# A change to a kernel

A Trainium2 kernel in Tile. Each change is traced through the code before it is run; then its result is given, and at the end why.

## The kernel

This version passes the check below. Parts that the changes do not touch are left out, as marked.

~~~python
from contextlib import ExitStack
import concourse.bass as bass
import concourse.tile as tile
from concourse import mybir
from concourse.masks import make_identity
from concourse._compat import with_exitstack
F32 = mybir.dt.float32
F32R = mybir.dt.float32r
BF16 = mybir.dt.bfloat16
I32 = mybir.dt.int32
AF = mybir.ActivationFunctionType
OP = mybir.AluOpType
AX = mybir.AxisListType
ENG = mybir.EngineType
PSUM = bass.MemoryType.PSUM
DRAM = bass.MemoryType.DRAM
P = 128
T = 4
Q = 19
STEP = 25
BIG = 4096
CAP = 64
EPS = 1e-5
LOWEST = -3.4028234663852886e38
def bcast_rows(ap, n):
    return bass.AP(tensor=ap.tensor, offset=ap.offset, ap=[[0, P], [1, n]])
@with_exitstack
def tile_gps_layer(ctx: ExitStack, tc: tile.TileContext, a, out):
    nc = tc.nc
    x, src, dst = a["x"], a["src"], a["dst"]
    N, D = x.shape
    E = src.shape[0]
    F = a["W0_0"].shape[1]
    NE, _, FE = a["W1e"].shape
    DC, FC, EC = D // P, F // P, FE // P
    H = 8
    DK = D // H
    NB = -(-(N + 1) // P)
    NGRP = -(-NB // T)
    J = NB + 1
    SPAN = NB * P + P
    TILES = (2 * N) // P + NE
    BLANK = NE * SPAN
    NOWHERE, NONE = 2 ** 13, 2 ** 16
    W = D + 1
    GW = (0, W)
    def rows_of(b):
        return min(P, N - b * P)
    def blocks(g):
        return range(g * T, min(NB, g * T + T))
    def load_rows(tiles, bs, queue):
        whole = [b for b in bs if rows_of(b) == P]
        if whole:
            queue.dma_start(
                tiles[:, :len(whole)],
                x[whole[0] * P:(whole[-1] + 1) * P, :].rearrange("(t p) d -> p t d", p=P))
        for i, b in enumerate(bs):
            if (r := rows_of(b)) < P:
                nc.vector.memset(tiles[:, i], 0.0)
                if r > 0:
                    queue.dma_start(tiles[:r, i], x[b * P:b * P + r, :])
    const = ctx.enter_context(tc.tile_pool(name="const", bufs=1))
    dram = ctx.enter_context(tc.tile_pool(name="dram", bufs=1, space=DRAM))
    xnT_d = dram.tile([P, DC, NB * P], F32, name="xnT_d")
    btab = dram.tile([NB * P, D], F32, name="btab")
    rdeg_d = dram.tile([NB * P], F32, name="rdeg_d")
    adjd = dram.tile([NGRP, P, NB, T * P], BF16, name="adjd")
    b1row = dram.tile([NE * FE], F32, name="b1row")
    ybuf = dram.tile([TILES * P, D], F32, name="ybuf")
    tab = dram.tile([NB * P, W], F32, name="tab")
    corr = dram.tile([(NB + 1) * P, W], F32, name="corr")
    ident = const.tile([P, P], F32, name="ident")
    make_identity(nc, ident)
    ones = const.tile([P, P], F32, name="ones")
    nc.vector.memset(ones, 1.0)
    onesb = const.tile([P, P], BF16, name="onesb")
    nc.vector.memset(onesb, 1.0)
    eps = const.tile([P, 1], F32, name="eps")
    nc.vector.memset(eps, EPS)
    jmp = const.tile([P, P], I32, name="jmp")
    nc.gpsimd.iota(jmp, pattern=[[1, P]], base=0, channel_multiplier=-1)
    after = const.tile([P, P], BF16, name="after")
    nc.vector.tensor_scalar(after, jmp, 0.0, None, op0=OP.is_gt)
    before = const.tile([P, P], F32, name="before")
    nc.vector.tensor_scalar(before, jmp, 0.0, None, op0=OP.is_lt)
    spool_ctx = tc.tile_pool(name="sent", bufs=1, side="right")
    spool = spool_ctx.__enter__()
    sent = spool.tile([P, NB, 2, D], F32R, name="sent")
    ppool_ctx = tc.tile_pool(name="place", bufs=1, side="right")
    ppool = ppool_ctx.__enter__()
    iota_i = ppool.tile([P, P], I32, name="iota_i")
    nc.gpsimd.iota(iota_i, pattern=[[1, P]], base=0, channel_multiplier=0)
    iota1 = ppool.tile([P, P], BF16, name="iota1")
    nc.vector.tensor_scalar(iota1, iota_i, 1.0, None, op0=OP.add)
    place = ppool.tile([P, NB, J, 2], BF16, name="place")
    iota2 = ppool.tile([P, P, 2], BF16, name="iota2")
    nc.vector.tensor_copy(iota2, iota1[:, :, None].to_broadcast([P, P, 2]))
    deg = const.tile([P, NB], F32, name="deg")
    rdeg = const.tile([P, NB], F32, name="rdeg")
    misfit = const.tile([1, 1], I32, name="misfit")
    wmix = const.tile([P, DC, D], F32, name="wmix")
    bsumb = const.tile([P, D], F32, name="bsumb")
    with ExitStack() as p1:
        w1 = p1.enter_context(tc.tile_pool(name="wmix", bufs=1))
        pr = p1.enter_context(tc.tile_pool(name="pr", bufs=3, space=PSUM))
        pl_ = p1.enter_context(tc.tile_pool(name="pl", bufs=2, space=PSUM))
        pt1 = p1.enter_context(tc.tile_pool(name="pt1", bufs=2, space=PSUM))
        pgm = p1.enter_context(tc.tile_pool(name="pgm", bufs=1, space=PSUM))
        NP = -(-NB // 2)
        full = max(d for d in range(1, P + 1) if E % d == 0)
        PER = E // full
        CS = PER // STEP
        with ExitStack() as samples:
            sp = samples.enter_context(tc.tile_pool(name="samples", bufs=1))
            dsts = sp.tile([P, PER], I32, name="dsts")
            nc.sync.dma_start(dsts[:full], dst.rearrange("(p k) -> p k", k=PER))
            smf = sp.tile([P, CS], F32, name="smf")
            nc.vector.tensor_copy(smf[:full], dsts[:full].rearrange("p (c s) -> p c s", s=STEP)[:, :, 0])
            edge_i = sp.tile([P, NB], I32, name="edge_i")
            nc.gpsimd.iota(edge_i, pattern=[[P, NB]], base=0, channel_multiplier=0)
            edge = sp.tile([P, NB], F32, name="edge")
            nc.vector.tensor_copy(edge, edge_i)
            less = sp.tile([P, NB, CS], F32, name="less")
            nc.vector.tensor_tensor(less[:full], smf[:full, None, :].to_broadcast([full, NB, CS]),
                                    edge[:full, :, None].to_broadcast([full, NB, CS]), op=OP.is_lt)
            cnt = sp.tile([P, NB], F32, name="cnt")
            nc.vector.tensor_reduce(cnt[:full], less[:full], AX.X, OP.add)
            pb = pt1.tile([P, 512], F32, name="tp")
            nc.tensor.matmul(pb[:1, :NB], ones[:full, :1], cnt[:full], start=True, stop=True)
            begin_f = sp.tile([1, NB], F32, name="begin_f")
            nc.vector.tensor_scalar(begin_f, pb[:1, :NB], -1.0, float(STEP), op0=OP.add, op1=OP.mult)
            begin = w1.tile([1, NB], I32, name="begin")
            nc.vector.tensor_scalar(begin, begin_f, 0.0, float(E - Q * P), op0=OP.max, op1=OP.min)
            row_i = sp.tile([P, NP, Q, 2], I32, name="row_i")
            nc.gpsimd.iota(row_i, pattern=[[2, NP], [0, Q], [1, 2]], base=0, channel_multiplier=0)
            row = w1.tile([P, NP, Q, 2], BF16, name="row")
            nc.vector.tensor_copy(row, row_i)
            bsum = bsumb[:1]
            rowb = sp.tile([1, 3, D], F32, name="rowb")
# ... lines 140 to 142 left out
        wk = p1.enter_context(tc.tile_pool(name="work1", bufs=2))
        sm = p1.enter_context(tc.tile_pool(name="small", bufs=2))
        jdx_i = w1.tile([P, J, 2], I32, name="jdx_i")
        nc.gpsimd.iota(jdx_i, pattern=[[1, J], [0, 2]], base=64, channel_multiplier=0)
        jdx = w1.tile([P, J, 2], BF16, name="jdx")
        nc.vector.tensor_copy(jdx, jdx_i)
        mark = w1.tile([P, P], BF16, name="mark")
        nc.vector.tensor_scalar(mark, jmp, 0.0, float(BIG), op0=OP.is_equal, op1=OP.mult)
        nc.vector.tensor_add(mark, mark, after)
        wkv = w1.tile([P, DC, 2 * D], F32, name="wkv")
        nc.scalar.dma_start(wkv, a["WkvT"].rearrange("(c p) f -> p c f", p=P))
        bkv = w1.tile([1, 2 * D], F32, name="bkv")
        nc.scalar.dma_start(bkv, a["bkv"].rearrange("(o f) -> o f", o=1))
        wq = w1.tile([P, DC, D], F32, name="wq")
        nc.scalar.dma_start(wq, a["Wq"].rearrange("(c p) f -> p c f", p=P))
        wfc = w1.tile([P, DC, D], F32, name="wfc")
        nc.scalar.dma_start(wfc, a["WfcT"].rearrange("(c p) f -> p c f", p=P))
        bq = w1.tile([P, DC], F32, name="bq")
        nc.scalar.dma_start(bq, a["bq"])
        XB = 2
        xns = [w1.tile([P, T, W], F32, name=f"xn{k}") for k in range(XB)]
        for xn in xns:
            nc.vector.memset(xn[:, :, D:], 1.0)
        fits = w1.tile([P, NP, Q, 2], BF16, name="fits")
        gram = pgm.tile([P, 512], F32, name="gram")
# ... lines 168 to 170 left out
        eds = w1.tile([P, NP, 2, 2, Q], I32, name="eds")
        if NB % 2:
            nc.vector.memset(eds[:, NP - 1, :, 1], 0)
        p1.enter_context(tc.manual_schedule(engines={ENG.PE, ENG.DVE, ENG.Activation, ENG.SP}))
        def load_nodes(g):
            load_rows(xns[g % XB][:, :, :D], blocks(g), nc.sync)
        def nodes(g):
# ... lines 178 to 180 left out
            st = wk.tile([P, T, nc.vector.BN_STATS_DIM], F32, name="st")
            mv = wk.tile([P, T, nc.vector.BN_AGGR_DIM], F32, name="mv")
# ... lines 183 to 188 left out
            sd = wk.tile([P, T], F32, name="sd")
            rs = wk.tile([P, T], F32, name="rs")
            off = wk.tile([P, T], F32, name="off")
# ... lines 192 to 205 left out
            xnT = wk.tile([P, DC, T * P], F32, name="xnT", bufs=1)
            for c in range(DC):
                tp = pt1.tile([P, T * P], F32, name="tp")
# ... lines 209 to 226 left out
        def load_edges(n):
            for _, w in zip(range(n), windows):
                at = nc.sync.value_load(begin[0:1, w:w + 1], min_val=0, max_val=E - Q * P)
                for k, e in enumerate((dst, src)):
                    nc.sync.dma_start(eds[:, w // 2, k, w % 2],
                                      e[bass.ds(at, Q * P)].rearrange("(p q) -> p q", q=Q))
        PB, PK = 2, 4
        NBAT = -(-NP // PB)
        facts, hots, ranks = {}, {}, {}
        def pairs(b, size):
            return slice(b * size, min(NP, b * size + size))
        def edges(k):
# ... lines 239 to 241 left out
            tmp = sm.tile([P, PK, 2, 2, Q], I32, name="tmp", bufs=1)
            blk = sm.tile([P, PK, 2, Q, 2], BF16, name="blk", bufs=1)
            loc = sm.tile([P, PK, 2, Q, 2], BF16, name="loc", bufs=1)
# ... lines 245 to 251 left out
            def flat(t):
                return t.rearrange("p a q r -> p a (q r)")
            def tile_(name, dt=BF16, **kw):
                return flat(sm.tile([P, PK, Q, 2], dt, name=name, **kw)[:, :n])
# ... lines 256 to 273 left out
            key = sm.tile([P, PK, Q, 2], BF16, name="key")
# ... lines 275 to 277 left out
            pay = sm.tile([P, PK, 2, Q, 2], BF16, name="pay")
# ... lines 279 to 286 left out
        def of_batch(b):
            k, i = divmod(b, PK // PB)
            n = min(PB, NP - b * PB)
            key, pay, *rest = facts[k]
            s = slice(i * PB, i * PB + n)
            return n, key[:, s], pay[:, s], *(t[:, s] for t in rest)
        QS = [(q, min(Q, q + 4)) for q in range(0, Q, 4)]
        def rank_of(b, m):
            hot, sofar = hots[b]
            i, (q0, q1) = m // len(QS), QS[m % len(QS)]
            pp = pr.tile([P, 4, J * 2], F32, name="rk")
# ... lines 298 to 308 left out
        def count(b):
            n, key, *_ = of_batch(b)
            hot = wk.tile([P, PB, Q, J, 2], BF16, name="hot")
# ... lines 312 to 317 left out
            sofar = wk.tile([P, PB, Q // 2, J * 2], BF16, name="sofar")
# ... lines 319 to 327 left out
        def assign(b):
            n, key, pay, mask, own, base = of_batch(b)
            hot, _ = hots[b]
            rank = sm.tile([P, PB, Q, 2], F32, name="rank")
# ... lines 332 to 337 left out
            def flat(t):
                return t.rearrange("p a q r -> p a (q r)")
            rk = flat(rank[:, :n])
            room = sm.tile([P, PB, Q, 2], F32, name="room")
# ... lines 342 to 349 left out
            slot = sm.tile([P, PB, Q, 2], BF16, name="slot")
            nc.vector.tensor_mul(flat(slot[:, :n]), rk, flat(fit))
            yield
            for i in range(n):
                routes = []
                for q0, q1 in QS:
                    nq = q1 - q0
                    route = wk.tile([P, 4, P, 2], BF16, name="route", bufs=7)
# ... lines 358 to 363 left out
                for q0, q1 in ((0, 8), (8, Q)):
                    carry = wk.tile([P, Q - 8, 2, J, 2], BF16, name="carry", bufs=3)
# ... lines 366 to 372 left out
                pl = pl_.tile([P, 2, 2, J], F32, name="rt")
# ... lines 374 to 391 left out
        def mixing():
# ... lines 393 to 405 left out
            tp = pt1.tile([P, 512], F32, name="tp")
# ... lines 407 to 410 left out
            tp = pt1.tile([P, 512], F32, name="tp")
# ... lines 412 to 416 left out
            for i in range(DC):
                pm = pt1.tile([P, 512], F32, name="tp")
# ... lines 419 to 423 left out
            pm = pt1.tile([P, 512], F32, name="tp")
# ... lines 425 to 436 left out
            for c in range(DC):
                cs = slice(c * P, (c + 1) * P)
                vs = slice(D + c * P, D + (c + 1) * P)
                pm = pt1.tile([P, 512], F32, name="tp")
# ... lines 441 to 443 left out
                nc.tensor.matmul(pm[:, :P], plain[:, vs], bkv[:, cs], start=False, stop=False)
                nc.tensor.matmul(pm[:, :P], bkv[:, vs], biased[:, cs], start=False, stop=True)
                for h in range(P // DK):
                    s = slice(h * DK, (h + 1) * DK)
# ... lines 448 to 450 left out
            for c in range(DC):
                pm = pt1.tile([P, 512], F32, name="tp")
                nc.tensor.matmul(pm[:, :D], vk[:, c, :], wfc[:, c, :], start=True, stop=True)
                nc.scalar.copy(m1[:, c, :], pm[:, :D])
                yield
            yield
            for i in range(DC):
                pm = pt1.tile([P, 512], F32, name="tp")
# ... lines 459 to 463 left out
            pm = pt1.tile([P, 512], F32, name="tp")
# ... lines 465 to 471 left out
            pm = pt1.tile([P, 512], F32, name="tp")
            nc.tensor.matmul(pm[:, :D], ones[:1, :], bsum, start=True, stop=True)
            nc.scalar.copy(bsumb, pm[:, :D])
        def chained(*parts):
            for part in parts:
                yield from part
        EARLY = 2
# ... lines 479 to 488 left out
        load_edges(PK * 2)
        left = chained(*(nodes(g) for g in range(EARLY, NGRP)), mixing())
        per_round = -(-(NGRP - EARLY) * 26 // max(1, NBAT - 2))
        for b in range(NBAT):
            ahead_ = count(b + 1) if b + 1 < NBAT else iter(())
            k = b // (PK // PB) + 1
            more = edges(k) if b % (PK // PB) == 0 and k * PK < NP else iter(())
            next(ahead_, None)
            next(more, None)
# ... lines 498 to 511 left out
        kept = w1.tile([P, 1], F32, name="kept")
        nc.vector.tensor_reduce(kept, fits.rearrange("p a q r -> p (a q r)"), AX.X, OP.add)
        pm = pt1.tile([P, 512], F32, name="tp")
        nc.tensor.matmul(pm[:1, :1], ones[:, :1], kept, start=True, stop=True)
        nc.vector.tensor_scalar(misfit, pm[:1, :1], float(E), None, op0=OP.not_equal)
    wpool_ctx = tc.tile_pool(name="wgnn", bufs=1)
    wpool = wpool_ctx.__enter__()
    weights = {}
    for name in ("W0_0", "W1_0", "W0_1", "W1_1"):
        k, f = a[name].shape
        weights[name] = wpool.tile([P, k // P, f], F32, name="w" + name)
        nc.gpsimd.dma_start(weights[name], a[name].rearrange("(c p) f -> p c f", p=P))
    bh2 = wpool.tile([P, 2, FC], F32, name="bh2")
    nc.gpsimd.dma_start(bh2, a["bh"])
    bh = wpool.tile([P, FC], F32, name="bh")
    nc.gpsimd.tensor_add(bh, bh2[:, 0], bh2[:, 1])
    apool_ctx = tc.tile_pool(name="agg", bufs=1)
    apool = apool_ctx.__enter__()
    aggT = apool.tile([P, DC, NB * P], F32, name="aggT")
    degp = apool.tile([P, NB, NGRP], F32, name="degp")
    def products(pg, sums, adj, g, j):
        n = len(blocks(g))
        if j == 0:
            sums[g] = [pg.tile([P, T * P], F32, name=f"sum{c}") for c in range(DC)]
        for c in range(DC):
            for k in range(2):
                nc.tensor.matmul(sums[g][c][:, :n * P], sent[:, j, k, c * P:(c + 1) * P],
                                 adj[:, :n * P], start=(j == 0 and k == 0),
                                 stop=(j == NB - 1 and k == 1))
    steps = [(g, j) for g in range(NGRP) for j in range(NB)]
    def aggregate():
        with ExitStack() as s:
            hp = s.enter_context(tc.tile_pool(name="hots", bufs=4))
            ap = s.enter_context(tc.tile_pool(name="adj", bufs=4))
            pa = s.enter_context(tc.tile_pool(name="pa", bufs=4, space=PSUM))
            pg = s.enter_context(tc.tile_pool(name="pg", bufs=2, space=PSUM))
            s.enter_context(tc.manual_schedule(engines={ENG.PE, ENG.DVE, ENG.Activation}))
            hots, adjs, sums = {}, {}, {}
            def one_hots(t):
                g, j = steps[t]
                bs = blocks(g)
                n = len(bs)
                def compared(m, v0):
                    oh = hp.tile([P, m, P, 2], BF16, name=f"oh{m}")
                    nc.vector.tensor_tensor(
                        oh, iota2[:, None].to_broadcast([P, m, P, 2]),
                        place[:, j, v0:v0 + m, None, :].to_broadcast([P, m, P, 2]), op=OP.is_equal)
                    return oh
                hots[t] = (compared(n, bs[0]), compared(1, NB) if j in bs else None)
            def adjacency(t):
                g, j = steps[t]
                n = len(blocks(g))
                pt = pa.tile([P, T * P], F32, name="pt")
                oh, rest = hots.pop(t)
                for k, i in enumerate(blocks(g)):
                    cols = pt[:, k * P:(k + 1) * P]
                    if i == j:
                        todo = [(o, r) for o in (oh[:, k], rest[:, 0]) for r in range(2)]
                    else:
                        todo = [(oh[:, k], int(j > i))]
                    for m, (o, r) in enumerate(todo):
                        nc.tensor.matmul(cols, o[:, :, r], o[:, :, 1 - r], start=(m == 0),
                                         stop=(m + 1 == len(todo)))
                adj = ap.tile([P, T * P], F32R, name="adj")
                nc.scalar.activation(adj[:, :n * P], pt[:, :n * P], AF.Copy,
                                     accum_out=degp[:, j, g:g + 1])
                adjs[t] = adj
            def keep(t):
                g, j = steps[t]
                n = len(blocks(g))
                kept = ap.tile([P, T * P], BF16, name="kept")
                nc.vector.tensor_copy(kept[:, :n * P], adjs[t][:, :n * P].bitcast(F32))
                nc.sync.dma_start(adjd[g, :, j, :n * P], kept[:, :n * P])
            AH, AB = 3, 2
            for t in range(len(steps) + AH):
                if t < len(steps):
                    one_hots(t)
                if 0 <= t - AH + AB < len(steps):
                    adjacency(t - AH + AB)
                if t >= AH:
                    g, j = steps[t - AH]
                    keep(t - AH)
                    products(pg, sums, adjs.pop(t - AH), g, j)
                    if j == NB - 1:
                        n = len(blocks(g))
                        cols = slice(g * T * P, (g * T + n) * P)
                        nc.vector.tensor_copy(aggT[:, 0, cols], sums[g][0][:, :n * P])
                        nc.scalar.copy(aggT[:, 1, cols], sums[g][1][:, :n * P])
    def aggregate_any(first_conv):
        CE = E // P
        with tc.If(nc.values_load(misfit[0:1, 0:1], min_val=0, max_val=1) == 1), ExitStack() as s:
            wk = s.enter_context(tc.tile_pool(name="any", bufs=1))
            pp = s.enter_context(tc.tile_pool(name="pany", bufs=1, space=PSUM))
            zero = wk.tile([P, W], F32, name="zero")
            nc.vector.memset(zero, 0.0)
            for b in range(NB + 1):
                nc.sync.dma_start(corr[b * P:(b + 1) * P, :], zero)
            for b in range(NB):
                v = wk.tile([P, W], F32, name="v")
# ... lines 611 to 613 left out
                if r > 0:
                    nc.vector.tensor_add(v[:r, :D], sent[:r, b, 0].bitcast(F32),
                                         sent[:r, b, 1].bitcast(F32))
                nc.sync.dma_start(tab[b * P:(b + 1) * P, :], v)
            spare = wk.tile([P, 1], F32, name="spare")
            sp_i = wk.tile([P, 1], I32, name="sp_i")
            nc.gpsimd.iota(sp_i, pattern=[[0, 1]], base=NB * P, channel_multiplier=1)
            nc.vector.tensor_copy(spare, sp_i)
            def column(load):
                for k in range(2):
                    ix = wk.tile([P, 2], I32, name="ix")
                    load(ix, k)
                    rowsv = wk.tile([P, W], F32, name="rowsv")
                    nc.gpsimd.indirect_dma_start(
                        out=rowsv, out_offset=None, in_=tab,
                        in_offset=bass.IndirectOffsetOnAxis(ap=ix[:, 1:2], axis=0))
                    to = wk.tile([P, 1], F32, name="to")
                    nc.vector.tensor_copy(to, ix[:, 0:1])
                    dg = wk.tile([P, P], F32, name="dg")
                    nc.vector.tensor_scalar(dg, ident, to, None, op0=OP.mult)
                    pt = pp.tile([P, P], F32, name="pt")
                    nc.tensor.matmul(pt, ones, dg, start=True, stop=True)
                    same = wk.tile([P, P], F32, name="same")
                    nc.vector.tensor_scalar(same, pt, to, None, op0=OP.is_equal)
                    pm = pp.tile([P, W], F32, name="pm")
                    nc.tensor.matmul(pm, same, rowsv, start=True, stop=True)
                    earlier = wk.tile([P, P], F32, name="earlier")
                    nc.vector.tensor_mul(earlier, same, before)
                    seen = wk.tile([P, 1], F32, name="seen")
                    nc.vector.tensor_reduce(seen, earlier, AX.X, OP.max)
                    at = wk.tile([P, 1], F32, name="at")
# ... lines 645 to 647 left out
                    at_i = wk.tile([P, 1], I32, name="at_i")
                    nc.vector.tensor_copy(at_i, at)
                    cur = wk.tile([P, W], F32, name="cur")
                    nc.gpsimd.indirect_dma_start(
                        out=cur, out_offset=None, in_=corr,
                        in_offset=bass.IndirectOffsetOnAxis(ap=at_i, axis=0))
                    nc.vector.tensor_add(cur, cur, pm)
                    nc.gpsimd.indirect_dma_start(
                        out=corr, out_offset=bass.IndirectOffsetOnAxis(ap=at_i, axis=0),
                        in_=cur, in_offset=None)
            def full_column(c):
                def load(ix, k):
                    for m, e in enumerate((dst, src) if k == 0 else (src, dst)):
                        nc.sync.dma_start(ix[:, m:m + 1],
                                          e[bass.ds(c * P, P)].rearrange("(p o) -> p o", o=1))
                return load
            with tc.For_i(0, CE, 1) as c:
                column(full_column(c))
            if E % P:
                def load(ix, k):
                    nc.vector.memset(ix, N)
                    for m, e in enumerate((dst, src) if k == 0 else (src, dst)):
                        nc.sync.dma_start(ix[:E % P, m:m + 1],
                                          e[CE * P:].rearrange("(p o) -> p o", o=1))
                column(load)
            for b in range(NB):
                v = wk.tile([P, W], F32, name="v2")
                nc.sync.dma_start(v, corr[b * P:(b + 1) * P, :])
                if first_conv:
                    for c in range(DC):
                        pt = pp.tile([P, P], F32, name="pt")
# ... lines 679 to 681 left out
                else:
                    base = wk.tile([P, D], F32, name="base")
                    nc.sync.dma_start(base, btab[b * P:(b + 1) * P, :])
                    nc.vector.scalar_tensor_tensor(base, v[:, :D], rdeg[:, b:b + 1], base,
                                                   op0=OP.mult, op1=OP.add)
                    nc.sync.dma_start(btab[b * P:(b + 1) * P, :], base)
            if not first_conv:
                nc.vector.memset(rdeg, 0.0)
    aggregate()
    nc.vector.tensor_reduce(deg, degp, AX.X, OP.add)
    aggregate_any(True)
    ppool_ctx.__exit__(None, None, None)
    JL = 7
    lp_ctx = tc.tile_pool(name="reload", bufs=2, side="right")
    lp = lp_ctx.__enter__()
    loaded = {}
    def reload(t):
        g, j = steps[t]
        n = len(blocks(g))
        many = lp.tile([P, JL, T * P], BF16, name="many")
        nc.sync.dma_start(many[:, :, :n * P], adjd[g, :, j:j + JL, :n * P])
        loaded[g, j] = many
    with ExitStack() as p2:
        wk = p2.enter_context(tc.tile_pool(name="work2", bufs=2))
        ph = p2.enter_context(tc.tile_pool(name="ph", bufs=4, space=PSUM))
        py = p2.enter_context(tc.tile_pool(name="py", bufs=2, space=PSUM))
        p2.enter_context(tc.manual_schedule(engines={ENG.PE, ENG.DVE, ENG.Activation, ENG.SP}))
        w = weights
        loads = {}
        def load_group(g):
            bs = blocks(g)
            cols = slice(bs[0] * P, (bs[-1] + 1) * P)
            xnT = wk.tile([P, DC, T * P], F32, name="xnT2")
            nc.sync.dma_start(xnT[:, :, :len(bs) * P], xnT_d[:, :, cols])
            loads[g] = xnT
        load_group(0)
        nc.vector.tensor_scalar(rdeg, deg, 1.0, None, op0=OP.max)
        nc.vector.reciprocal(rdeg, rdeg)
        pd = py.tile([P, 512], F32, name="pz")
        nc.tensor.transpose(pd[:NB, :P], rdeg, ident)
        rdT = wk.tile([P, T * P], F32, name="hT0", bufs=1)[:NB, :P]
        nc.vector.tensor_copy(rdT, pd[:NB, :P])
        nc.sync.dma_start(rdeg_d.rearrange("(b p) -> b p", p=P), rdT)
        for g in range(NGRP):
            bs = blocks(g)
            n = len(bs)
            cols = slice(bs[0] * P, (bs[-1] + 1) * P)
            xnT = loads.pop(g)
            rd = wk.tile([P, T * P], F32, name="rd", bufs=1)
            nc.sync.dma_start(rd[:, :n * P], bcast_rows(rdeg_d[cols], n * P))
            bt = wk.tile([P, T, D], F32, name="bt", bufs=1)
            load_rows(bt, bs, nc.sync)
            if g + 1 < NGRP:
                load_group(g + 1)
            pm = [ph.tile([P, 512], F32, name="mm") for _ in range(FC)]
            for f in range(FC):
                for c in range(DC):
                    nc.tensor.matmul(pm[f][:, :n * P], w["W0_0"][:, c, f * P:(f + 1) * P],
                                     xnT[:, c, :n * P], start=(c == 0), stop=False)
            for c in range(DC):
# ... lines 742 to 744 left out
            hT = [wk.tile([P, T * P], F32, name=f"hT{f}", bufs=1) for f in range(FC)]
            for f in range(FC):
                for c in range(DC):
                    nc.tensor.matmul(pm[f][:, :n * P], w["W1_0"][:, c, f * P:(f + 1) * P],
                                     aggT[:, c, cols], start=False, stop=(c == DC - 1))
                nc.scalar.activation(hT[f][:, :n * P], pm[f][:, :n * P], AF.Relu, bias=bh[:, f:f + 1])
            for i, b in enumerate(bs):
                ts = slice(i * P, (i + 1) * P)
                pb = py.tile([P, 512], F32, name="pb")
# ... lines 754 to 756 left out
                for f in range(FC):
                    nc.tensor.matmul(pb[:, :D], hT[f][:, ts], w["W0_1"][:, f, :], start=False,
                                     stop=(f == FC - 1))
                nc.vector.tensor_add(bt[:, i], bt[:, i], pb[:, :D])
                pz = py.tile([P, 512], F32, name="pz")
                for f in range(FC):
                    nc.tensor.matmul(pz[:, :D], hT[f][:, ts], w["W1_1"][:, f, :], start=(f == 0),
                                     stop=(f == FC - 1))
                nc.scalar.copy(sent[:, b, 0], pz[:, :D])
                nc.vector.tensor_sub(sent[:, b, 1], pz[:, :D], sent[:, b, 0].bitcast(F32))
            nc.sync.dma_start(btab[cols, :].rearrange("(t p) d -> p t d", p=P), bt[:, :n])
            if g == 1:
                for t in range(0, 2 * JL, JL):
# ... lines 770 to 773 left out
    WT, OTHER, SUM, SD, MEAN, R = range(D, D + 6)
    lists = dram.tile([BLANK + P, R], F32, name="lists")
    sync = mybir.DependencyInfo(mybir.DependencyClass.Sync, mybir.DependencyReason.DATA)
    gc = ctx.enter_context(tc.tile_pool(name="gate", bufs=1))
    wg = gc.tile([P, DC, NE], F32, name="wg")
    nc.sync.dma_start(wg, a["Wg"].rearrange("(c p) e -> p c e", p=P))
    bg2 = gc.tile([P, 2, NE], F32, name="bg2")
    nc.sync.dma_start(bg2, bcast_rows(a["bgate"], 2 * NE).rearrange("p (k e) -> p k e", e=NE))
    bg = gc.tile([P, NE], F32, name="bg")
    nc.vector.tensor_add(bg, bg2[:, 0], bg2[:, 1])
    first = gc.tile([P, T, NE], F32, name="first")
    for e in range(NE):
        nc.vector.memset(first[:, :, e], float(NE - e))
    lowest = gc.tile([P, T, NE], F32, name="lowest")
    nc.vector.memset(lowest, LOWEST)
    home_i = gc.tile([P, NE], I32, name="home_i")
    nc.gpsimd.iota(home_i, pattern=[[SPAN, NE]], base=0, channel_multiplier=0)
    home = gc.tile([P, NE], F32, name="home")
    nc.vector.tensor_copy(home, home_i)
    tok_i = gc.tile([P, NB], I32, name="tok_i")
    nc.gpsimd.iota(tok_i, pattern=[[P, NB]], base=0, channel_multiplier=1)
    tok = gc.tile([P, NB], F32, name="tok")
    nc.vector.tensor_copy(tok, tok_i)
    blank = gc.tile([P, R], F32, name="blank")
    nc.vector.memset(blank, 0.0)
    nc.vector.memset(blank[:, OTHER:OTHER + 1], float(NONE))
    nc.vector.memset(blank[:, SUM:SUM + 1], float(NOWHERE))
    nc.sync.dma_start(lists[BLANK:, :], blank)
    ahead = gc.tile([P, NB + 1, NE], BF16, name="ahead")
    nc.vector.memset(ahead[:, 0], 0.0)
    plan = gc.tile([1, 2, P], I32, name="plan")
    ends = gc.tile([1, NE], I32, name="ends")
    shift = gc.tile([P, NE], F32, name="shift")
    we1 = ctx.enter_context(tc.tile_pool(name="wexp1", bufs=1))
    w1e = we1.tile([P, NE, DC, FE], F32, name="w1e")
    b1c = we1.tile([P, NE, FE], F32, name="b1c")
    listed = []
    with ExitStack() as p3:
        wk = p3.enter_context(tc.tile_pool(name="work3", bufs=2))
        ap = p3.enter_context(tc.tile_pool(name="adj2", bufs=5))
        pg = p3.enter_context(tc.tile_pool(name="pg2", bufs=2, space=PSUM))
        ps = p3.enter_context(tc.tile_pool(name="ps3", bufs=2, space=PSUM))
        py = p3.enter_context(tc.tile_pool(name="py3", bufs=2, space=PSUM))
        p3.enter_context(tc.manual_schedule(engines={ENG.PE, ENG.DVE, ENG.Activation}))
        adjs, sums = {}, {}
        def widen(t):
            g, j = steps[t]
            n = len(blocks(g))
            adj = ap.tile([P, T * P], F32R, name="adj2")
            from_ = loaded[g, j - j % JL][:, j % JL, :n * P]
            if t % 2:
                nc.scalar.copy(adj[:, :n * P], from_)
            else:
                nc.vector.tensor_copy(adj[:, :n * P], from_)
            adjs[t] = adj
        def gate(g):
            bs = blocks(g)
            n = len(bs)
            bt = wk.tile([P, T, D], F32, name="bt3")
            nc.sync.dma_start(
                bt[:, :n], btab[bs[0] * P:(bs[-1] + 1) * P, :].rearrange("(t p) d -> p t d", p=P))
            agT = wk.tile([P, DC, T * P], F32, name="agT", bufs=1)
            nc.vector.tensor_copy(agT[:, 0, :n * P], sums[g][0][:, :n * P])
            nc.scalar.copy(agT[:, 1, :n * P], sums[g][1][:, :n * P])
            yield
            yield
            st = wk.tile([P, T, nc.vector.BN_STATS_DIM], F32, name="st3")
            mv = wk.tile([P, T, nc.vector.BN_AGGR_DIM], F32, name="mv3")
            sd = wk.tile([P, T], F32, name="sd3")
            rs = wk.tile([P, T], F32, name="rs3")
            for i, b in enumerate(bs):
                pt = py.tile([P, 512], F32, name="py")
# ... lines 846 to 857 left out
            rows = wk.tile([P, T, 2, R], F32, name="rows", bufs=1)
            for i in range(n):
                nc.vector.tensor_scalar(rows[:, i, 0, :D], bt[:, i], mv[:, i, 0:1], rs[:, i:i + 1],
                                        op0=OP.subtract, op1=OP.mult)
                yield
            nc.gpsimd.tensor_copy(rows[:, :n, 1, :D], rows[:, :n, 0, :D])
            nc.gpsimd.tensor_copy(rows[:, :n, :, SD], sd[:, :n, None].to_broadcast([P, n, 2]))
            nc.gpsimd.tensor_copy(rows[:, :n, :, MEAN], mv[:, :n, 0:1].to_broadcast([P, n, 2]))
            yield
            yT = wk.tile([P, DC, T * P], F32, name="yT", bufs=1)
            for c in range(DC):
                tp = ps.tile([P, T * P], F32, name="tp")
# ... lines 870 to 875 left out
            lg = wk.tile([P, T, NE], F32, name="lg")
            pl = py.tile([P, 512], F32, name="py")
# ... lines 878 to 884 left out
            top = wk.tile([P, 2, T], F32, name="top")
            rank = wk.tile([P, 2, T], F32, name="rank")
            pick = wk.tile([P, 2, T, NE], F32, name="pick")
            l2 = wk.tile([P, T, NE], F32, name="l2")
            nc.vector.tensor_copy(l2[:, :n], lg[:, :n])
            for k in range(2):
# ... lines 891 to 894 left out
                yield
                nc.vector.tensor_mul(pk, pk, first[:, :n])
                nc.vector.tensor_reduce(rank[:, k, :n], pk, AX.X, OP.max)
                yield
                nc.vector.tensor_tensor(pk, first[:, :n],
                                        rank[:, k, :n, None].to_broadcast([P, n, NE]),
                                        op=OP.is_equal)
# ... lines 902 to 904 left out
            gw = wk.tile([P, 2, T], F32, name="gw")
            ex = wk.tile([P, T], F32, name="ex")
            nc.vector.tensor_sub(ex[:, :n], top[:, 1, :n], top[:, 0, :n])
            nc.scalar.activation(ex[:, :n], ex[:, :n], AF.Exp)
            both = wk.tile([P, T, NE], BF16, name="both")
            nc.vector.tensor_add(both[:, :n], pick[:, 0, :n], pick[:, 1, :n])
            yield
            for i, b in enumerate(bs):
                if (r := rows_of(b)) < P:
                    nc.vector.memset(both[:, i], 0.0)
# ... lines 915 to 918 left out
            pr = py.tile([P, 512], F32, name="py")
            nc.tensor.matmul(pr[:, :n * NE], after, both[:, :n].rearrange("p t e -> p (t e)"),
                             start=True, stop=False)
            nc.tensor.matmul(pr[:, :n * NE], onesb,
                             ahead[:, bs[0]:bs[-1] + 1].rearrange("p t e -> p (t e)"),
                             start=False, stop=True)
            nc.vector.tensor_scalar(gw[:, 0, :n], ex[:, :n], 1.0, None, op0=OP.add)
            nc.vector.reciprocal(gw[:, 0, :n], gw[:, 0, :n])
# ... lines 927 to 930 left out
            at = wk.tile([P, T, NE], F32, name="at")
            nc.vector.tensor_tensor(at[:, :n], pr[:, :n * NE].rearrange("p (t e) -> p t e", e=NE),
                                    home[:, None, :].to_broadcast([P, n, NE]), op=OP.add)
            place_f = wk.tile([P, 2, T], F32, name="place_f")
            place_i = wk.tile([P, 2, T], I32, name="place_i")
# ... lines 936 to 941 left out
            late = wk.tile([P, 2, T], F32, name="late")
# ... lines 943 to 946 left out
            for k in range(2):
                nc.vector.scalar_tensor_tensor(rows[:, :n, k, SUM], late[:, k, :n], float(NOWHERE),
                                               tok[:, bs[0]:bs[-1] + 1], op0=OP.mult, op1=OP.add)
                nc.vector.scalar_tensor_tensor(rows[:, :n, k, OTHER], late[:, k, :n], float(NONE),
                                               place_f[:, 1 - k, :n], op0=OP.mult, op1=OP.add)
                yield
            for i, b in enumerate(bs):
                r = rows_of(b)
                if r <= 0:
                    continue
                for k in range(2):
                    st_ = nc.gpsimd.indirect_dma_start(
                        out=lists,
                        out_offset=bass.IndirectOffsetOnAxis(ap=place_i[:r, k, i:i + 1], axis=0),
                        in_=rows[:r, i, k], in_offset=None)
                    tc.declare_no_dep(st_.ins, group="lists", reason="every row has its own place")
                    tc.add_to_no_dep_group("lists", st_.ins)
                    listed.append(st_)
            if g < NE:
                nc.gpsimd.dma_start(w1e[:, g], a["W1e"][g].rearrange("(c p) f -> p c f", p=P))
            elif g == NE:
                nc.gpsimd.dma_start(b1c.rearrange("p e f -> p (e f)"), bcast_rows(b1row, NE * FE))
        AH = 4
        running = iter(())
        for t in range(len(steps) + AH):
            if t < len(steps):
                if steps[t][1] % JL == 0 and steps[t] not in loaded:
                    reload(t)
                widen(t)
            next(running, None)
            if t >= AH:
                g, j = steps[t - AH]
                products(pg, sums, adjs.pop(t - AH), g, j)
                if j == NB - 1:
# ... lines 981 to 985 left out
        pn = py.tile([P, 512], F32, name="py")
        nc.tensor.matmul(pn[:, :NE], onesb, ahead[:, NB], start=True, stop=True)
        nc.vector.tensor_add(ends, pn[:1, :NE], home[:1])
        for e in range(NE):
# ... lines 990 to 994 left out
        til_i = wk.tile([P, NE], I32, name="til_i")
        nc.vector.tensor_scalar(til_i, pn[:, :NE], float(P - 1), None, op0=OP.add)
        nc.vector.tensor_scalar(til_i, til_i, 7, None, op0=OP.logical_shift_right)
        per = wk.tile([P, 2, NE], F32, name="per")
        nc.vector.memset(per[:, 0], 1.0)
        nc.vector.tensor_copy(per[:, 1], til_i)
        upto = wk.tile([P, NE], F32, name="upto")
# ... lines 1002 to 1005 left out
        past = wk.tile([P, NE], F32, name="past")
        nc.vector.tensor_scalar(past, upto, tok[:, 0:1], None, op0=OP.is_le)
        nc.vector.tensor_mul(per, per, past[:, None, :].to_broadcast([P, 2, NE]))
        of = wk.tile([P, 2], F32, name="of")
        nc.vector.tensor_reduce(of, per, AX.X, OP.add)
        spec = wk.tile([P, 2], F32, name="spec")
# ... lines 1012 to 1017 left out
        diag = wk.tile([P, 2, P], F32, name="diag", bufs=1)
        nc.vector.tensor_tensor(diag, ident[:, None, :].to_broadcast([P, 2, P]),
                                spec[:, :, None].to_broadcast([P, 2, P]), op=OP.mult)
        pd = py.tile([P, 512], F32, name="py")
        nc.tensor.matmul(pd[:1, :2 * P], ones[:, :1], diag.rearrange("p k t -> p (k t)"), start=True,
                         stop=True)
        nc.vector.tensor_copy(plan.rearrange("o k t -> o (k t)"), pd[:1, :2 * P])
    lp_ctx.__exit__(None, None, None)
    spool_ctx.__exit__(None, None, None)
    we = ctx.enter_context(tc.tile_pool(name="wexp", bufs=1, side="right"))
    w2e = we.tile([P, NE, EC, D], F32, name="w2e")
    for e in range(NE):
        nc.sync.dma_start(w2e[:, e], a["W2e"][e].rearrange("(c p) d -> p c d", p=P))
    b2c = we.tile([P, NE, D], F32, name="b2c")
    nc.sync.dma_start(b2c.rearrange("p e d -> p (e d)"), bcast_rows(a["b2e"], NE * D))
    with ExitStack() as p4:
        wk = p4.enter_context(tc.tile_pool(name="work4", bufs=4))
        pt4 = p4.enter_context(tc.tile_pool(name="pt4", bufs=2, space=PSUM))
        ph4 = p4.enter_context(tc.tile_pool(name="ph4", bufs=2, space=PSUM))
        po4 = p4.enter_context(tc.tile_pool(name="po4", bufs=2, space=PSUM))
        p4.enter_context(tc.manual_schedule(
            engines={ENG.PE, ENG.DVE, ENG.Activation, ENG.SP, ENG.Pool}))
        tiles, pre, hid, yTs, whose, outs = {}, {}, {}, {}, {}, {}
        gots = [wk.tile([P, D], F32, name=f"got{k}", bufs=1) for k in range(4)]
        for got in gots:
            nc.vector.memset(got, 0.0)
        def load(t):
            at = nc.sync.value_load(plan[0:1, 1, t:t + 1], min_val=0, max_val=BLANK)
            row = wk.tile([P, R], F32, name="row", bufs=9)
            ld = nc.sync.dma_start(row, lists[bass.ds(at, P), :])
            for st in listed:
                tc.add_manual_dep(ld.ins, st.ins.name, sync, reason="lists are complete")
            tiles[t] = row
        def turn(t):
            row = tiles[t]
            tp = pt4.tile([P, DC, P], F32, name="tp4")
            for c in range(DC):
                nc.tensor.transpose(tp[:, c], row[:, c * P:(c + 1) * P], ident)
            yT = wk.tile([P, DC, P], F32, name="yT4")
            nc.scalar.copy(yT, tp)
            yTs[t] = yT
        def up(t):
            yT = yTs.pop(t)
            e, e2 = (q.value_load(plan[0:1, 0, t:t + 1], min_val=0, max_val=NE - 1)
                     for q in (nc.tensor, nc.vector))
            whose[t] = e, e2
            pm = ph4.tile([P, FE], F32, name="pm4")
            for c in range(DC):
                nc.tensor.matmul(pm, yT[:, c], w1e[:, bass.ds(e, 1), c, :].rearrange("p o f -> p (o f)"),
                                 start=(c == 0), stop=(c == DC - 1))
            hb = wk.tile([P, FE], F32, name="hb")
            nc.vector.tensor_add(hb, pm, b1c[:, bass.ds(e2, 1), :].rearrange("p o f -> p (o f)"))
            pre[t] = hb
        def hidden(t):
            hb = pre.pop(t)
            tp = ph4.tile([P, EC, P], F32, name="th4")
            for f in range(EC):
                nc.tensor.transpose(tp[:, f], hb[:, f * P:(f + 1) * P], ident)
            hT = wk.tile([P, EC, P], F32, name="hT4")
            nc.scalar.activation(hT, tp, AF.Relu)
            hid[t] = hT
        def down(t):
            hT, row = hid.pop(t), tiles[t]
            e, e2 = whose.pop(t)
            po = po4.tile([P, D], F32, name="po4")
            for f in range(EC):
                nc.tensor.matmul(po, hT[:, f], w2e[:, bass.ds(e, 1), f, :].rearrange("p o d -> p (o d)"),
                                 start=(f == 0), stop=(f == EC - 1))
            res = wk.tile([P, D], F32, name="res", bufs=5)
            nc.vector.tensor_add(res, po, b2c[:, bass.ds(e2, 1), :].rearrange("p o d -> p (o d)"))
            nc.scalar.mul(res, res, row[:, WT:WT + 1])
            st = nc.sync.dma_start(ybuf[t * P:(t + 1) * P, :], res)
            if t >= 2:
                tc.declare_no_dep(st.ins, group="gathers", reason="they read rows of lists before")
            over = wk.tile([P, NE], F32, name="over")
            nc.vector.tensor_scalar(over, home, row[:, OTHER:OTHER + 1], None, op0=OP.is_le)
            nc.vector.tensor_mul(over, over, shift)
            by = wk.tile([P, 2], F32, name="by")
            nc.vector.tensor_reduce(by[:, 0:1], over, AX.X, OP.add)
            nc.vector.memset(by[:, 1:], 0.0)
            at = wk.tile([P, 2], I32, name="at", bufs=6)
            nc.vector.tensor_add(at, row[:, OTHER:SUM + 1], by)
            outs[t] = res, at
        def gather(t):
            ga = nc.gpsimd.indirect_dma_start(
                out=gots[t % 4], out_offset=None, in_=ybuf,
                in_offset=bass.IndirectOffsetOnAxis(ap=outs[t][1][:, 0:1], axis=0),
                bounds_check=TILES * P - 1, oob_is_err=False)
            tc.add_to_no_dep_group("gathers", ga.ins)
        def total(t):
            res, at = outs.pop(t)
            row = tiles.pop(t)
            both = wk.tile([P, D], F32, name="both")
# ... lines 1111 to 1138 left out
def kernel(**inputs):
# ... lines 1140 to 1143 left out
    def by_partition(b):
        return b.reshape(*b.shape[:-1], -1, P)
# ... lines 1146 to 1162 left out
    a = {k[3:-5]: nc.dram_tensor(k, x.shape, mybir.dt.from_np(x.dtype), kind="ExternalInput").ap()
         for k, x in arrays.items()}
    out = nc.dram_tensor("out_0_dram", v["x"].shape, F32, kind="ExternalOutput").ap()
# ... lines 1166 to 1170 left out
~~~

## The check

Each version is built for the chip and then run in the instruction-level simulator with its race detector on. The run must end, and the outputs must be finite and agree with the reference within bounds. A version can fail by a data race, a semaphore race, a deadlock, NaN or inf, wrong values, a read of memory that it has not written, or a refusal by the build. The simulator fills memory that was never written with NaN and refuses most reads of bytes that still belong to an earlier tile. Tile gives a tile its slot at its first write; tiles of one tag take their slots in the order in which the code first writes them, while other ready work may be reordered; a deadlock over slots is found when the kernel is built. The race detector takes semaphore waits and drains, with what follows from them, as order. Queue order serves between TensorE's matmuls and transposes, except in the row-tile case below; on another engine it does not order a compute instruction's write after an earlier compute instruction's read, whatever the distance. It also counts as data races, when nothing orders them, two engines on one PSUM bank and 32-partition quadrant, reads included; two matmuls from different row tiles of one tiling mode into one bank and quadrant; and two Pool instructions in which different Q7 cores both read or both write the same 16 partitions, the cores being counted from each operand's start partition. A wait on an engine's compute instruction covers its earlier compute instructions. Most reads of SBUF or PSUM bytes last written under another tensor's name are refused, padding included.

## Change 1, to the kernel above

~~~diff
--- before.py
+++ after.py
@@ -517,10 +517,12 @@
     wpool_ctx = tc.tile_pool(name="wgnn", bufs=1)
     wpool = wpool_ctx.__enter__()
     weights = {}
-    for name in ("W0_0", "W1_0", "W0_1", "W1_1"):
-        k, f = a[name].shape
-        weights[name] = wpool.tile([P, k // P, f], F32, name="w" + name)
-        nc.gpsimd.dma_start(weights[name], a[name].rearrange("(c p) f -> p c f", p=P))
+    def load_weights(pool, queue, *names):
+        for name in names:
+            k, f = a[name].shape
+            weights[name] = pool.tile([P, k // P, f], F32, name="w" + name)
+            queue.dma_start(weights[name], a[name].rearrange("(c p) f -> p c f", p=P))
+    load_weights(wpool, nc.gpsimd, "W0_0", "W1_0")
     bh2 = wpool.tile([P, 2, FC], F32, name="bh2")
     nc.gpsimd.dma_start(bh2, a["bh"])
     bh = wpool.tile([P, FC], F32, name="bh")
@@ -529,26 +531,38 @@
     apool = apool_ctx.__enter__()
     aggT = apool.tile([P, DC, NB * P], F32, name="aggT")
     degp = apool.tile([P, NB, NGRP], F32, name="degp")
-    def products(pg, sums, adj, g, j):
+    def products(pg, sums, adj, g, j, first, last):
         n = len(blocks(g))
-        if j == 0:
+        if first:
             sums[g] = [pg.tile([P, T * P], F32, name=f"sum{c}") for c in range(DC)]
         for c in range(DC):
             for k in range(2):
                 nc.tensor.matmul(sums[g][c][:, :n * P], sent[:, j, k, c * P:(c + 1) * P],
-                                 adj[:, :n * P], start=(j == 0 and k == 0),
-                                 stop=(j == NB - 1 and k == 1))
+                                 adj[:, :n * P], start=(first and k == 0),
+                                 stop=(last and k == 1))
     steps = [(g, j) for g in range(NGRP) for j in range(NB)]
     def aggregate():
         with ExitStack() as s:
-            hp = s.enter_context(tc.tile_pool(name="hots", bufs=4))
+            hp = s.enter_context(tc.tile_pool(name="hots", bufs=3))
             ap = s.enter_context(tc.tile_pool(name="adj", bufs=4))
+            tp_ = s.enter_context(tc.tile_pool(name="turned", bufs=3))
             pa = s.enter_context(tc.tile_pool(name="pa", bufs=4, space=PSUM))
             pg = s.enter_context(tc.tile_pool(name="pg", bufs=2, space=PSUM))
-            s.enter_context(tc.manual_schedule(engines={ENG.PE, ENG.DVE, ENG.Activation}))
-            hots, adjs, sums = {}, {}, {}
+            s.enter_context(tc.manual_schedule(engines={ENG.PE, ENG.DVE, ENG.Activation, ENG.SP}))
+            hots, adjs, sums, turned = {}, {}, {}, {}
+            order = [(g, j) for g in range(NGRP) for j in (*range(g * T, NB), *range(g * T))]
+            def is_turned(t):
+                g, j = order[t]
+                return j < g * T
+            def turn_tiles(t):
+                g, j = order[t]
+                bs = blocks(g)
+                tl = tp_.tile([P, T, T, P], BF16, name="turned")
+                for k, i in enumerate(bs):
+                    nc.sync.dma_start(tl[:, :, k, :], adjd[j // T, :, i, :], transpose=True)
+                turned[g, j] = tl
             def one_hots(t):
-                g, j = steps[t]
+                g, j = order[t]
                 bs = blocks(g)
                 n = len(bs)
                 def compared(m, v0):
@@ -559,8 +573,15 @@
                     return oh
                 hots[t] = (compared(n, bs[0]), compared(1, NB) if j in bs else None)
             def adjacency(t):
-                g, j = steps[t]
+                g, j = order[t]
                 n = len(blocks(g))
+                adj = ap.tile([P, T * P], F32R, name="adj")
+                adjs[t] = adj
+                if is_turned(t):
+                    tl = turned[g, j - j % T]
+                    nc.scalar.activation(adj[:, :n * P].rearrange("p (k q) -> p k q", q=P),
+                                         tl[:, j % T, :n], AF.Copy, accum_out=degp[:, j, g:g + 1])
+                    return
                 pt = pa.tile([P, T * P], F32, name="pt")
                 oh, rest = hots.pop(t)
                 for k, i in enumerate(blocks(g)):
@@ -572,27 +593,36 @@
                     for m, (o, r) in enumerate(todo):
                         nc.tensor.matmul(cols, o[:, :, r], o[:, :, 1 - r], start=(m == 0),
                                          stop=(m + 1 == len(todo)))
-                adj = ap.tile([P, T * P], F32R, name="adj")
                 nc.scalar.activation(adj[:, :n * P], pt[:, :n * P], AF.Copy,
                                      accum_out=degp[:, j, g:g + 1])
-                adjs[t] = adj
             def keep(t):
-                g, j = steps[t]
+                g, j = order[t]
                 n = len(blocks(g))
+                if is_turned(t):
+                    if j % T == T - 1:
+                        tl = turned.pop((g, j - j % T))
+                        nc.sync.dma_start(
+                            adjd[g, :, j - T + 1:j + 1, :n * P].rearrange("p j (k q) -> p j k q", q=P),
+                            tl[:, :, :n, :])
+                    return
                 kept = ap.tile([P, T * P], BF16, name="kept")
                 nc.vector.tensor_copy(kept[:, :n * P], adjs[t][:, :n * P].bitcast(F32))
                 nc.sync.dma_start(adjd[g, :, j, :n * P], kept[:, :n * P])
-            AH, AB = 3, 2
-            for t in range(len(steps) + AH):
-                if t < len(steps):
+            AT, AH, AB = 12, 3, 2
+            for t in range(-AT + AH, len(order) + AH):
+                if t + AT - AH < len(order) and is_turned(t + AT - AH) \
+                        and order[t + AT - AH][1] % T == 0:
+                    turn_tiles(t + AT - AH)
+                if 0 <= t < len(order) and not is_turned(t):
                     one_hots(t)
-                if 0 <= t - AH + AB < len(steps):
+                if 0 <= t - AH + AB < len(order):
                     adjacency(t - AH + AB)
                 if t >= AH:
-                    g, j = steps[t - AH]
+                    g, j = order[t - AH]
                     keep(t - AH)
-                    products(pg, sums, adjs.pop(t - AH), g, j)
-                    if j == NB - 1:
+                    edge = [(g * T - 1) % NB, g * T]
+                    products(pg, sums, adjs.pop(t - AH), g, j, j == edge[1], j == edge[0])
+                    if j == edge[0]:
                         n = len(blocks(g))
                         cols = slice(g * T * P, (g * T + n) * P)
                         nc.vector.tensor_copy(aggT[:, 0, cols], sums[g][0][:, :n * P])
@@ -715,6 +745,7 @@
             nc.sync.dma_start(xnT[:, :, :len(bs) * P], xnT_d[:, :, cols])
             loads[g] = xnT
         load_group(0)
+        load_weights(p2.enter_context(tc.tile_pool(name="wgnn2", bufs=1)), nc.scalar, "W0_1", "W1_1")
         nc.vector.tensor_scalar(rdeg, deg, 1.0, None, op0=OP.max)
         nc.vector.reciprocal(rdeg, rdeg)
         pd = py.tile([P, 512], F32, name="pz")
@@ -976,7 +1007,7 @@
             next(running, None)
             if t >= AH:
                 g, j = steps[t - AH]
-                products(pg, sums, adjs.pop(t - AH), g, j)
+                products(pg, sums, adjs.pop(t - AH), g, j, j == 0, j == NB - 1)
                 if j == NB - 1:
                     for _ in running:
                         pass
~~~

### Trace

1. Hunks in diff order.
   - Weights: `load_weights` replaces the loop. Only `W0_0` and `W1_0` go into `wgnn` on the Pool queue.
   - `products` takes `first` and `last` in place of tests on `j`.
   - `aggregate` pools: `hots` goes from 4 to 3 buffers. A new pool `turned` has 3 buffers of bf16 `[P, T, T, P]`. `ENG.SP` joins the manual schedule, and `order` replaces `steps`.
   - `turn_tiles`: transposing SP DMAs go from `adjd` into the tag `turned`.
   - `adjacency`: the `adj` tile is made earlier, and turned steps read `tl` on ScalarE.
   - `keep`: turned steps write `adjd` once per four `j`, by an SP DMA that reads `tl`.
   - Loop: `AT, AH, AB = 12, 3, 2`, starting at `t = -9`, with `edge` naming the first and last `j`.
   - Second phase: `W0_1` and `W1_1` go into `wgnn2` on the ScalarE queue. The later `products` call passes `j == 0, j == NB - 1`.

2. Weights. Do all four keys exist before use? `w = weights` binds the same dictionary. `load_weights(p2..., nc.scalar, "W0_1", "W1_1")` runs before the group loop that first reads `w["W0_1"]`. The bytes are written under those tile names by tracked DMAs. F32 to F32 needs no cast, so a queue other than Pool is legal.

3. Accumulation flags. For g=0, `order` gives j = 0..NB-1 and `edge = [NB-1, 0]`, so first is j=0 and last is j=NB-1. For g=1, j runs 4..NB-1 and then 0..3, and `edge = [3, 4]`, so first is 4 and last is 3. For the last group, first is g*T and last is g*T-1. Each bank gets one start and one stop, and `sums[g]` is created at the first. The later call reproduces the old tests.

4. Values of a turned tile. `turn_tiles` at (g, j) reads `adjd[j // T, :, i, :]`, which is [128, 512]: rows are nodes of block i, columns are nodes of blocks j..j+3. The target `tl[:, :, k, :]` is [128, 4, 128]. Is a transposed block the right block? The fallback path puts every edge in twice, `(dst, src) if k == 0 else (src, dst)`, so the wanted matrix is symmetric, and block (j, i) is the transpose of block (i, j). The diagonal is never turned, as j < g*T. Part of `assign` is left out, so slot contents are not traced. bf16 is a 2-byte dtype, the issuer is SP and the target is SBUF, which the Trainium skill's DMA page requires of the transpose.

5. Is `adjd` written before it is read? Take g=1, j=0: it needs group 0 at j'=4..7, kept at order indices 4..7. The turn comes nine ahead of index 2*NB-4, and the preceding iteration kept up to 2*NB-4-13. For general g, the worst source is group g-1 at j' in `blocks(g)`. These are the early part of that group's order, index at most (g-1)*NB+2T-1. The read comes after keep of index (g+1)*NB-T-13. For NB of 17 or more the writes are earlier in program order, so Tile can record the dependence on the DRAM tile. All columns are present, as j // T < g is a full group.

6. Size of NB. The drawn shapes are not printed. The gating phase loads `w1e[:, g]` only `if g < NE` and `b1c` only `elif g == NE`, so NGRP is at least NE+1. Top-2 routing among NE experts, with NE of 4 or more, gives NGRP ≥ 5 and NB ≥ 17. `adjd[g, :, j:j + JL]` with JL=7 steps whole sevens, pointing at NB such as 21, 28, 35 or more. The window of 2432 edges per block against 64-entry caps per cell also points at a large NB. A group g=4 with 16 turned steps is therefore to be expected.

7. Slots of tag `turned`, bufs=3. Let s be the order index of (4, 0). Turned indices s..s+15 are consecutive, and four tiles are made.
   - Tile A (j=0..3): `turn_tiles` at t+9 = s, so at iteration t = s-9.
   - Tile B (j=4..7): t = s-5.
   - Tile C (j=8..11): t = s-1.
   - Tile D (j=12..15): t = s+3.

   When is A last read? `adjacency(t - AH + AB)` is index t-1, so the activation of index s+3 comes at iteration s+4. `keep(t - AH)` with `if j % T == T - 1` is index s+3 at iteration s+6. There the SP DMA `nc.sync.dma_start(adjd[g, :, j - T + 1:j + 1, ...], tl[:, :, :n, :])` reads A.

   So A lives from iteration s-9 to s+6, while D is first written at s+3. At that point A, B and C hold the three slots, and four are wanted.

8. Could earlier tiles free a slot in time? Groups 1, 2 and 3 make one, two and three tiles and never exceed three at once. From group 3 to group 4 the tiles of group 3 end at index 4*NB-1. Group 4 starts with NB-16 unturned steps. Whatever remains from group 3 only adds to the occupancy. The three slots taken by A, B and C cannot be avoided.

9. Can D simply wait? D's first writer is the transposing DMA on `nc.sync`. A's release depends on all its accessors, and one is the keep DMA, also on `nc.sync`. The manual schedule now names `ENG.SP`, so the SP instructions stay in the order of the code: D's transposes at iteration s+3 come before A's keep DMA at s+6. SP would wait at D for A's release, which needs an instruction behind it on SP. Even A's activation for index s+2, traced at iteration s+3, comes after `turn_tiles` in that iteration, though on ScalarE it could go on. The SP keep DMA cannot. This is a cycle: D's write waits for A's release, A's release for A's keep DMA, and that DMA for D's write by SP order.

10. Could another queue carry the keep? The turned branch of `keep` names `nc.sync` explicitly, and no other issuer is used. The cycle holds for every g ≥ 4, first met at g=4.

11. The other pools. `hots` with 3: `one_hots(t)` and `adjacency(t-1)` keep two alive, which fits. `adj` with 4: created at t-1 and consumed at t-3, so three are alive. `kept` is freed by its own DMA, and `pt` only by ScalarE. Space: `turned` adds 3 × 4096 bytes and `hots` loses 2560 bytes. Two weights leave `wgnn`, so growth is small and the total cannot be formed from the printed shapes.

12. Weighing. Flags, values, dependences and the other pools close. The `turned` tag needs four slots but has three, and the release it waits for sits behind the waiter on SP. This is independent of timing, and the build should find it when it assigns slots. The only reservation is that NB is inferred: fewer than 17 blocks would never make the fourth tile. The forecast is a deadlock.

Verdict before the run: it deadlocks (chance of passing: 8 in 100).

### Result

The version deadlocked.

~~~text
DeadlockException: Deadlock detected!
Tile turned_7674 (needed by I-7675, InstDmaTransposeAnt from kernel.py::562) is waiting for a slot of tag 'turned' (without tag= or offset=, a tile's tag is its name) of pool 'turned' (bufs=3); all of that tag's slots are held by turned_7483, turned_7552, turned_7621.
If the tiles on a line above must be live at the same time, raise bufs= for their tag or give some of them another tag.
  line 1197, in kernel: with tile.TileContext(nc) as tc:
~~~

## Trying a fix

Steps 7 and 9 found this: turned_7483, turned_7552 and turned_7621 hold all three slots (bufs=3), and turned_7674, needed by I-7675, is the fourth tile, whose transpose precedes the first tile's keep DMA on SP. A repair must put the transpose behind that DMA, which a shorter lead does without space.

~~~diff
--- before.py
+++ after.py
@@ -609,5 +609,5 @@
                 nc.vector.tensor_copy(kept[:, :n * P], adjs[t][:, :n * P].bitcast(F32))
                 nc.sync.dma_start(adjd[g, :, j, :n * P], kept[:, :n * P])
-            AT, AH, AB = 12, 3, 2
+            AT, AH, AB = 8, 3, 2
             for t in range(-AT + AH, len(order) + AH):
                 if t + AT - AH < len(order) and is_turned(t + AT - AH) \
~~~

A is now first written at s-5 and D at s+7, one iteration after A's keep DMA at s+6, so three slots suffice at every group, tiles being at least four indices apart. Each turn still precedes its first activation by six iterations, and its sources are kept even earlier. Space is unchanged. The open risk is a fault that the deadlock hid, such as the layout of the transposed DMA. Chance of passing: 82 in 100.

The patched version passed the check.

The run confirms that with `AT` at 8 the build gets past the slots and the values hold; the patched version was not run on a chip. It cures the fault and gives up four iterations of the transposes' lead. "A repair must put the transpose behind that DMA" is false: from the code, `bufs=4` on the pool `turned` would also break the cycle, a fifth tile starting only at s+7. Its space is untested.

## Why change 1 failed

The deciding rule is that a tile's first write waits until a slot's earlier tile has been released by all its accessors, and a manual schedule keeps a releasing instruction behind a waiting one that precedes it on the same engine. The slot part is in the message; the SP order comes from the code. Before the change no transposing DMA was there, SP was not in this schedule, and each `kept` tile's own DMA followed its write directly.

On a chip. The build stops while the instructions are being ordered, so no program exists and nothing reaches a chip.

The trace in hindsight. The forecast was right. Step 7 decided it, and step 9 added the SP order that shuts the cycle.

Step 12 is false in "fewer than 17 blocks would never make the fourth tile": at NB=13, group 2's tiles are kept at iterations 37 and 41, while group 3 starts tiles at 31 and 35, so a fourth is wanted at 35 (computed, not run). Step 8's "never exceed three at once" fails at that NB for the same reason, since it counts each group's tiles apart from those that the group before still holds. Step 10's "first met at g=4" fails there too: at NB=13 the cycle is met at g=3.

Step 6's NE of 4 or more, and so NB of 17 or more, is a guess: the shapes are not printed. Which group the message's four tiles belong to is not named either. Step 4 rested on `assign`, partly left out; the patched version's pass now settles its values in the simulator. No second fault showed.

To carry over. When a change prefetches tiles of one tag several steps ahead under a manual schedule, count the tiles alive between the iteration of first write and that of the last reader, across group boundaries too, and compare with bufs; where they exceed bufs, check whether any accessor of the oldest tile is issued behind the waiting write on the same engine, or waits for something that is.
